# A change to a kernel

A Trainium2 kernel in Tile for eight cores. Each change is traced through the code before it is run; then its result is given, and at the end why.

## The inputs

From the reference program:

~~~python
kernel_name = 'mk_adj_resnorm_d2_adj_r2_045272'
~~~

The reference program's inputs, by name, type and shape, before any split over the cores:

~~~text
x: bfloat16 [4096, 256]
adj: bfloat16 [4096, 4096]
L0_gnn_W: bfloat16 [256, 256]
L0_gnn_b: bfloat16 [256]
L1_gnn_W_sa: bfloat16 [256, 256]
L1_gnn_a_sa: bfloat16 [1, 512]
L1_gnn_W_gcnb: bfloat16 [256, 256]
L1_gnn_b_gcnb: bfloat16 [256]
L1_gnn_Wa: bfloat16 [1, 512]
L1_gnn_ba: bfloat16 [1]
L1_gnn_Wb: bfloat16 [1, 512]
L1_gnn_bb: bfloat16 [1]
~~~

## The kernel

This version passes the check below.

~~~python
import math
from concourse import bass, mybir
from concourse.masks import make_identity
ALU = mybir.AluOpType
AF = mybir.ActivationFunctionType
BF = mybir.dt.bfloat16
F32 = mybir.dt.float32
U16 = mybir.dt.uint16
NEG = -30000.0
R8 = 8
GW = 260
HW = 258
def input_shard_spec():
    c = ("core_a", "core_b", "hbm")
    return {"x": (c, None), "adj": (c, None)}
def kernel(tc, ins, outs):
    nc = tc.nc
    V, S, T, G, SY = nc.vector, nc.scalar, nc.tensor, nc.gpsimd, nc.sync
    out = outs[0].rearrange("(r t p) d -> t p r d", r=8, t=4)
    with (
        tc.sbuf_pool(name="sb", bufs=1) as sb,
        tc.sbuf_pool(name="wk", bufs=2) as wk,
        tc.psum_pool(name="ps", bufs=1) as ps,
    ):
        Y = [sb.tile([128, 8, 256], BF, name=f"Y{t}") for t in range(4)]
        GG = [sb.tile([128, 8, GW], BF, name=f"GG{t}") for t in range(4)]
        HH = [sb.tile([128, 8, HW], BF, name=f"HH{t}") for t in range(4)]
        OO = [sb.tile([128, 8, 256], BF, name=f"OO{t}") for t in range(4)]
        with tc.collective(
            replica_groups=[list(range(8))],
            shared_outs=[t[:] for t in Y + GG + HH + OO],
            sems=16,
        ) as cc:
            def bcast(k, dst, src):
                inc = cc.remote_dma_broadcast_einops(
                    dst[:].bitcast(U16), src.bitcast(U16), remote_sem=cc.sems[k], repeat="R p f -> S p R f"
                )
                cc.wait_inc(cc.sems[k], inc, acquire=[dst[:]])
            A = [sb.tile([128, 4096], BF, name=f"A{t}", tag=f"am{t}") for t in range(4)]
            def load_a(t, h, eng):
                eng.dma_start(
                    out=A[t][:, h * 1024 : (h + 1) * 1024],
                    in_=ins["adj"][t * 128 : (t + 1) * 128, h * 1024 : (h + 1) * 1024],
                )
            x = sb.tile([128, 4, 256], BF, name="x")
            W0 = sb.tile([128, 2, 256], BF, name="W0")
            SY.dma_start(out=x[:], in_=ins["x"].rearrange("(t p) d -> p t d", p=128))
            S.dma_start(out=W0[:], in_=ins["L0_gnn_W"].rearrange("(k p) d -> p k d", p=128))
            for t in range(4):
                for h in range(4):
                    load_a(t, h, SY)
            Wg = sb.tile([128, 2, 259], BF, name="Wg")
            Wh = sb.tile([128, 2, 259], BF, name="Wh")
            b0 = sb.tile([128, 256], BF, name="b0")
            bg = sb.tile([128, 256], BF, name="bg")
            asa = sb.tile([128, 512], BF, name="asa")
            ba = sb.tile([128, 2], BF, name="ba")
            war = sb.tile([8, 128], BF, name="war")
            SY.dma_start(out=b0[:], in_=ins["L0_gnn_b"][:].partition_broadcast(128))
            SY.dma_start(out=Wg[:, :, 0:256], in_=ins["L1_gnn_W_gcnb"].rearrange("(k p) d -> p k d", p=128))
            SY.dma_start(out=Wh[:, :, 0:256], in_=ins["L1_gnn_W_sa"].rearrange("(k p) d -> p k d", p=128))
            SY.dma_start(out=asa[:], in_=ins["L1_gnn_a_sa"].rearrange("o d -> (o d)").partition_broadcast(128))
            SY.dma_start(out=war[0:4, :], in_=ins["L1_gnn_Wa"].rearrange("o (k p) -> (o k) p", p=128))
            SY.dma_start(out=war[4:8, :], in_=ins["L1_gnn_Wb"].rearrange("o (k p) -> (o k) p", p=128))
            SY.dma_start(out=bg[:], in_=ins["L1_gnn_b_gcnb"][:].partition_broadcast(128))
            SY.dma_start(out=ba[:, 0:1], in_=ins["L1_gnn_ba"][:].partition_broadcast(128))
            SY.dma_start(out=ba[:, 1:2], in_=ins["L1_gnn_bb"][:].partition_broadcast(128))
            ident = sb.tile([128, 128], BF, name="ident")
            make_identity(nc, ident[:])
            ones = sb.tile([128, 128], BF, name="ones")
            V.memset(ones[:], 1.0)
            mhalf = sb.tile([128, 1], F32, name="mhalf")
            G.memset(mhalf[:], -0.5)
            ebase = sb.tile([128, 2], F32, name="ebase")
            G.memset(ebase[:, 0:1], math.exp(-0.01))
            G.memset(ebase[:, 1:2], math.exp(0.01))
            xw = sb.tile([128, 4, 256], F32, name="xw")
            for t in range(4):
                pt = ps.tile([128, 2, 128], BF, name="pt", tag="m", bufs=2)
                for k in range(2):
                    T.transpose(pt[:, k, :], x[:, t, k * 128 : (k + 1) * 128], ident[:])
                xT = wk.tile([128, 2, 128], BF, name="xT")
                S.activation(xT[:], pt[:], AF.Copy)
                px = ps.tile([128, 256], F32, name="px", tag="m", bufs=2)
                for k in range(2):
                    T.matmul(px[:], xT[:, k, :], W0[:, k, :], start=k == 0, stop=k == 1)
                y = wk.tile([128, 256], BF, name="y")
                S.activation(y[:], px[:], AF.Copy)
                V.tensor_copy(xw[:, t, :], px[:])
                bcast(t, Y[t], y[:])
            AT = [sb.tile([128, 8, 4, 128], BF, name=f"AT{t}") for t in range(4)]
            dinv = sb.tile([128, 4], F32, name="dinv")
            dg = sb.tile([128, 4, 2], F32, name="dg")
            xwc = sb.tile([128, 4, 256], F32, name="xwc")
            for t in range(4):
                for h in range(4):
                    pt = ps.tile([128, 2, 4, 128], BF, name="ptA", tag="tp", bufs=2)
                    for c in range(8):
                        T.transpose(
                            pt[:, c // 4, c % 4, :],
                            A[t][:, h * 1024 + c * 128 : h * 1024 + (c + 1) * 128],
                            ident[:],
                        )
                    dst = AT[t][:, 2 * h : 2 * h + 2, :, :]
                    if h % 4 == 3:
                        V.tensor_copy(dst, pt[:])
                    else:
                        S.activation(dst, pt[:], AF.Copy)
                for h in range(2):
                    jk = wk.tile([128, 2048], BF, name="jk")
                    V.tensor_scalar(
                        jk[:], A[t][:, h * 2048 : (h + 1) * 2048], 0.0, None,
                        ALU.not_equal, ALU.add, accum_out=dg[:, t, h : h + 1],
                    )
                dm = wk.tile([128, 1], F32, name="dm")
                V.tensor_scalar(dm[:], dg[:, t, 0:1], dg[:, t, 1:2], 1.0, ALU.add, ALU.max)
                rc = dinv[:, t : t + 1]
                V.reciprocal(rc, dm[:])
                r1 = wk.tile([128, 1], F32, name="r1")
                V.tensor_scalar(r1[:], rc, 1.0, None, ALU.add)
                V.scalar_tensor_tensor(xwc[:, t, :], xw[:, t, :], r1[:], b0[:], ALU.mult, ALU.add)
            jv = wk.tile([128, 256], F32, name="jv")
            vv = sb.tile([128, 2, 2], F32, name="vv")
            for s in range(2):
                for k in range(2):
                    V.scalar_tensor_tensor(
                        jv[:], Wh[:, k, 0:256], 1.0, asa[:, s * 256 : (s + 1) * 256],
                        ALU.mult, ALU.mult, accum_out=vv[:, k, s : s + 1],
                    )
            pw = ps.tile([128, 8], BF, name="pw", tag="m", bufs=2)
            T.transpose(pw[:], war[:], ident[0:8, 0:8])
            pwv = pw[:].rearrange("p (m s k) -> p k m s", m=2, s=2, k=2)
            V.tensor_copy(Wg[:, :, 256:258], pwv[:, :, :, 0])
            V.tensor_copy(Wh[:, :, 257:259], pwv[:, :, :, 1])
            V.tensor_copy(Wg[:, :, 258:259], vv[:, :, 1:2])
            V.tensor_copy(Wh[:, :, 256:257], vv[:, :, 0:1])
            vl = sb.tile([128, 2, 128], BF, name="vl")
            for k in range(2):
                V.tensor_scalar(vl[:, k, :], ones[:], vv[:, k, 0:1], -0.99, ALU.mult, ALU.mult)
            baf = sb.tile([128, 2], F32, name="baf")
            V.tensor_copy(baf[:], ba[:])
            x1h = sb.tile([128, 4, 256], F32, name="x1h")
            SL = sb.tile([128, 4, 128], F32, name="SL")
            gate = sb.tile([128, 4, 4], F32, name="gate")
            for i in range(4):
                acc = ps.tile([128, 512], F32, name="acc0", tag="a", bufs=4)
                n = 0
                for t in range(4):
                    for r in range(8):
                        T.matmul(acc[:, 0:256], AT[i][:, r, t, :], Y[t][:, r, :], start=n == 0, stop=n == 31)
                        n += 1
                u = wk.tile([128, 256], F32, name="u")
                V.scalar_tensor_tensor(u[:], acc[:, 0:256], dinv[:, i : i + 1], xwc[:, i, :], ALU.mult, ALU.add)
                u2 = wk.tile([128, 256], F32, name="u2")
                V.scalar_tensor_tensor(u2[:], u[:], 0.0, x[:, i, :], ALU.max, ALU.add)
                st = wk.tile([128, 8], F32, name="st")
                V.bn_stats(st[:, 0:6], u2[:])
                V.bn_aggr(st[:, 6:8], st[:, 0:6])
                ve = wk.tile([128, 1], F32, name="ve")
                V.tensor_scalar(ve[:], st[:, 7:8], 1e-5, None, ALU.add)
                rs = wk.tile([128, 1], F32, name="rs")
                G.tensor_tensor(rs[:], ve[:], mhalf[:], ALU.pow)
                x1b = wk.tile([128, 256], BF, name="x1b")
                V.tensor_scalar(x1b[:], u2[:], st[:, 6:7], rs[:], ALU.subtract, ALU.mult)
                pt = ps.tile([128, 2, 128], BF, name="ptx", tag="m", bufs=2)
                for k in range(2):
                    T.transpose(pt[:, k, :], x1b[:, k * 128 : (k + 1) * 128], ident[:])
                x1T = wk.tile([128, 2, 128], BF, name="x1T")
                V.tensor_copy(x1T[:], pt[:])
                pg = ps.tile([128, 512], F32, name="pg", tag="m", bufs=2)
                for k in range(2):
                    T.matmul(pg[:, 0:259], x1T[:, k, :], Wg[:, k, :], start=k == 0, stop=k == 1)
                gm = wk.tile([128, GW], BF, name="gm")
                V.tensor_copy(gm[:, 0:258], pg[:, 0:258])
                V.tensor_scalar(gm[:, 258:260].bitcast(F32), pg[:, 258:259], -0.99, None, ALU.mult)
                sr = wk.tile([128, 1], F32, name="sr")
                V.tensor_copy(sr[:], pg[:, 258:259])
                bcast(4 + i, GG[i], gm[:])
                ph = ps.tile([128, 512], F32, name="ph", tag="m", bufs=2)
                for k in range(2):
                    T.matmul(ph[:, 0:259], x1T[:, k, :], Wh[:, k, :], start=k == 0, stop=k == 1)
                q = wk.tile([128, 1], F32, name="q")
                G.tensor_tensor(q[:], ebase[:, 0:1], sr[:], ALU.pow)
                hm = wk.tile([128, HW], BF, name="hm")
                V.tensor_scalar(hm[:, 0:256], ph[:, 0:256], q[:], None, ALU.mult)
                V.tensor_copy(hm[:, 256:258], q[:].broadcast_to([128, 2]))
                V.tensor_copy(gate[:, i, 0:3], ph[:, 256:259])
                bcast(8 + i, HH[i], hm[:])
                pl = ps.tile([128, 128], F32, name="pl", tag="m", bufs=2)
                for k in range(2):
                    T.matmul(pl[:], vl[:, k, :], x1T[:, k, :], start=k == 0, stop=k == 1)
                S.activation(SL[:, i, :], pl[:], AF.Copy)
                V.tensor_scalar(x1h[:, i, :], u2[:], st[:, 6:7], rs[:], ALU.subtract, ALU.mult)
            ME = [sb.tile([128, 8, 4, 128], BF, name=f"ME{t}", tag=f"am{t}") for t in range(4)]
            for t in range(4):
                for i in range(4):
                    V.tensor_scalar(ME[t][:, :, i, :], AT[i][:, :, t, :], 0.0, NEG, ALU.is_equal, ALU.mult)
            accA = [ps.tile([128, 512], F32, name=f"accA{i}", tag="a", bufs=4) for i in range(4)]
            n = 0
            for t in range(4):
                for r in range(8):
                    for i in range(4):
                        T.matmul(accA[i][:, 0:258], AT[i][:, r, t, :], GG[t][:, r, 0:258], start=n == 0, stop=n == 31)
                    n += 1
            for t in range(4):
                srv = GG[t][:].bitcast(F32)
                for b in range(4):
                    v = wk.tile([128, 2, 512], F32, name="v", bufs=2)
                    for c in range(2):
                        r = b * 2 + c
                        V.scalar_tensor_tensor(
                            v[:, c, :], SL[:].rearrange("p a b -> p (a b)"), srv[:, r, 129:130],
                            ME[t][:, r].rearrange("p a b -> p (a b)"), ALU.add, ALU.min,
                        )
                    S.activation(ME[t][:, 2 * b : 2 * b + 2].rearrange("p r a b -> p r (a b)"), v[:], AF.Exp)
            gb = sb.tile([128, 4, 256], F32, name="gb")
            eps = sb.tile([128, 4], F32, name="eps")
            ga = sb.tile([128, 4, 2], F32, name="ga")
            for i in range(4):
                G.tensor_tensor(eps[:, i : i + 1], ebase[:, 1:2], gate[:, i, 0:1], ALU.pow)
                z = wk.tile([128, 2], F32, name="z")
                V.tensor_tensor(z[:], accA[i][:, 256:258], gate[:, i, 1:3], ALU.add)
                V.tensor_tensor(z[:], z[:], baf[:], ALU.add)
                th = wk.tile([128, 2], F32, name="th")
                S.activation(th[:], z[:], AF.Tanh, scale=0.5)
                V.tensor_scalar(ga[:, i, :], th[:], 1.0, 0.5, ALU.add, ALU.mult)
                gt = wk.tile([128, 256], F32, name="gt")
                V.tensor_tensor(gt[:], accA[i][:, 0:256], bg[:], ALU.add)
                S.activation(gb[:, i, :], gt[:], AF.Copy, scale=ga[:, i, 1:2])
            def fin(i, acc):
                den = wk.tile([128, 1], F32, name="den")
                V.scalar_tensor_tensor(den[:], eps[:, i : i + 1], 1e-5, acc[:, 256:257], ALU.mult, ALU.add)
                rd = wk.tile([128, 1], F32, name="rd")
                V.reciprocal(rd[:], den[:])
                ca = wk.tile([128, 1], F32, name="ca")
                V.tensor_tensor(ca[:], rd[:], ga[:, i, 0:1], ALU.mult)
                z = wk.tile([128, 256], F32, name="zz")
                V.scalar_tensor_tensor(z[:], acc[:, 0:256], ca[:], gb[:, i, :], ALU.mult, ALU.add)
                S.activation(z[:], z[:], AF.Tanh, scale=0.5)
                u = wk.tile([128, 256], F32, name="uu")
                V.scalar_tensor_tensor(u[:], z[:], 0.5, x1h[:, i, :], ALU.mult, ALU.add)
                st = wk.tile([128, 8], F32, name="st2")
                V.bn_stats(st[:, 0:6], u[:])
                V.bn_aggr(st[:, 6:8], st[:, 0:6])
                ve = wk.tile([128, 1], F32, name="ve2")
                V.tensor_scalar(ve[:], st[:, 7:8], 1e-5, None, ALU.add)
                rs = wk.tile([128, 1], F32, name="rs2")
                G.tensor_tensor(rs[:], ve[:], mhalf[:], ALU.pow)
                o = wk.tile([128, 256], BF, name="o")
                V.tensor_scalar(o[:], u[:], st[:, 6:7], rs[:], ALU.subtract, ALU.mult)
                bcast(12 + i, OO[i], o[:])
                SY.dma_start(out=out[i], in_=OO[i][:])
            accE = [
                ps.tile([128, 512], F32, name=f"accE{i}", tag="tp" if i < 2 else "m", bufs=2)
                for i in range(4)
            ]
            def emm(i, t, r, n):
                T.matmul(accE[i][:, 0:257], ME[t][:, r, i, :], HH[t][:, r, 0:257], start=n == 0, stop=n == 31)
            for n in range(32):
                for i in range(2):
                    emm(i, n // 8, n % 8, n)
            for i in range(2):
                fin(i, accE[i])
            for i in range(2, 4):
                for n in range(32):
                    emm(i, n // 8, n % 8, n)
                fin(i, accE[i])
~~~

## The check

Each version is built for the chip and then run in the instruction-level simulator with its race detector on. The run must end, and the outputs must be finite and agree with the reference within bounds. A version can fail by a data race, a semaphore race, a deadlock, NaN or inf, wrong values, a read of memory that it has not written, or a refusal by the build. The simulator fills memory that was never written with NaN and refuses most reads of bytes that still belong to an earlier tile. Tile gives a tile its slot at its first write; tiles of one tag take their slots in the order in which the code first writes them, while other ready work may be reordered; a deadlock over slots is found when the kernel is built.

## Change 1, to the kernel above

~~~diff
--- before.py
+++ after.py
@@ -3,11 +3,11 @@
 from concourse.masks import make_identity
 ALU = mybir.AluOpType
 AF = mybir.ActivationFunctionType
+ET = mybir.EngineType
 BF = mybir.dt.bfloat16
 F32 = mybir.dt.float32
 U16 = mybir.dt.uint16
 NEG = -30000.0
-R8 = 8
 GW = 260
 HW = 258
 def input_shard_spec():
@@ -17,6 +17,12 @@
     nc = tc.nc
     V, S, T, G, SY = nc.vector, nc.scalar, nc.tensor, nc.gpsimd, nc.sync
     out = outs[0].rearrange("(r t p) d -> t p r d", r=8, t=4)
+    plan = []
+    def at(time):
+        def deco(fn):
+            plan.append((time, len(plan), fn))
+            return fn
+        return deco
     with (
         tc.sbuf_pool(name="sb", bufs=1) as sb,
         tc.sbuf_pool(name="wk", bufs=2) as wk,
@@ -30,70 +36,92 @@
             replica_groups=[list(range(8))],
             shared_outs=[t[:] for t in Y + GG + HH + OO],
             sems=16,
-        ) as cc:
+        ) as cc, tc.manual_schedule(engines={ET.PE, ET.DVE, ET.Activation, ET.Pool}):
             def bcast(k, dst, src):
                 inc = cc.remote_dma_broadcast_einops(
                     dst[:].bitcast(U16), src.bitcast(U16), remote_sem=cc.sems[k], repeat="R p f -> S p R f"
                 )
                 cc.wait_inc(cc.sems[k], inc, acquire=[dst[:]])
             A = [sb.tile([128, 4096], BF, name=f"A{t}", tag=f"am{t}") for t in range(4)]
-            def load_a(t, h, eng):
-                eng.dma_start(
-                    out=A[t][:, h * 1024 : (h + 1) * 1024],
-                    in_=ins["adj"][t * 128 : (t + 1) * 128, h * 1024 : (h + 1) * 1024],
-                )
             x = sb.tile([128, 4, 256], BF, name="x")
             W0 = sb.tile([128, 2, 256], BF, name="W0")
-            SY.dma_start(out=x[:], in_=ins["x"].rearrange("(t p) d -> p t d", p=128))
-            S.dma_start(out=W0[:], in_=ins["L0_gnn_W"].rearrange("(k p) d -> p k d", p=128))
-            for t in range(4):
-                for h in range(4):
-                    load_a(t, h, SY)
             Wg = sb.tile([128, 2, 259], BF, name="Wg")
             Wh = sb.tile([128, 2, 259], BF, name="Wh")
             b0 = sb.tile([128, 256], BF, name="b0")
-            bg = sb.tile([128, 256], BF, name="bg")
             asa = sb.tile([128, 512], BF, name="asa")
-            ba = sb.tile([128, 2], BF, name="ba")
+            brow = sb.tile([1, 258], BF, name="brow")
             war = sb.tile([8, 128], BF, name="war")
+            def load_a(t):
+                for h in range(4):
+                    SY.dma_start(
+                        out=A[t][:, h * 1024 : (h + 1) * 1024],
+                        in_=ins["adj"][t * 128 : (t + 1) * 128, h * 1024 : (h + 1) * 1024],
+                    )
+            SY.dma_start(out=x[:], in_=ins["x"].rearrange("(t p) d -> p t d", p=128))
+            S.dma_start(out=W0[:], in_=ins["L0_gnn_W"].rearrange("(k p) d -> p k d", p=128))
+            load_a(0)
+            load_a(1)
+            SY.dma_start(out=Wh[:, :, 0:256], in_=ins["L1_gnn_W_sa"].rearrange("(k p) d -> p k d", p=128))
+            SY.dma_start(out=asa[:], in_=ins["L1_gnn_a_sa"].rearrange("o d -> (o d)").partition_broadcast(128))
             SY.dma_start(out=b0[:], in_=ins["L0_gnn_b"][:].partition_broadcast(128))
             SY.dma_start(out=Wg[:, :, 0:256], in_=ins["L1_gnn_W_gcnb"].rearrange("(k p) d -> p k d", p=128))
-            SY.dma_start(out=Wh[:, :, 0:256], in_=ins["L1_gnn_W_sa"].rearrange("(k p) d -> p k d", p=128))
-            SY.dma_start(out=asa[:], in_=ins["L1_gnn_a_sa"].rearrange("o d -> (o d)").partition_broadcast(128))
             SY.dma_start(out=war[0:4, :], in_=ins["L1_gnn_Wa"].rearrange("o (k p) -> (o k) p", p=128))
             SY.dma_start(out=war[4:8, :], in_=ins["L1_gnn_Wb"].rearrange("o (k p) -> (o k) p", p=128))
-            SY.dma_start(out=bg[:], in_=ins["L1_gnn_b_gcnb"][:].partition_broadcast(128))
-            SY.dma_start(out=ba[:, 0:1], in_=ins["L1_gnn_ba"][:].partition_broadcast(128))
-            SY.dma_start(out=ba[:, 1:2], in_=ins["L1_gnn_bb"][:].partition_broadcast(128))
+            SY.dma_start(out=brow[:, 0:256], in_=ins["L1_gnn_b_gcnb"][:].unsqueeze(0))
+            SY.dma_start(out=brow[:, 256:257], in_=ins["L1_gnn_ba"][:].unsqueeze(0))
+            SY.dma_start(out=brow[:, 257:258], in_=ins["L1_gnn_bb"][:].unsqueeze(0))
+            load_a(2)
+            load_a(3)
             ident = sb.tile([128, 128], BF, name="ident")
             make_identity(nc, ident[:])
             ones = sb.tile([128, 128], BF, name="ones")
             V.memset(ones[:], 1.0)
             mhalf = sb.tile([128, 1], F32, name="mhalf")
-            G.memset(mhalf[:], -0.5)
+            V.memset(mhalf[:], -0.5)
             ebase = sb.tile([128, 2], F32, name="ebase")
-            G.memset(ebase[:, 0:1], math.exp(-0.01))
-            G.memset(ebase[:, 1:2], math.exp(0.01))
+            V.memset(ebase[:, 0:1], math.exp(-0.01))
+            V.memset(ebase[:, 1:2], math.exp(0.01))
+            warm = sb.tile([128, 1], F32, name="warm")
+            S.activation(warm[:], mhalf[:], AF.Exp)
             xw = sb.tile([128, 4, 256], F32, name="xw")
+            yb = sb.tile([128, 4, 256], BF, name="yb")
+            xT = sb.tile([128, 4, 2, 128], BF, name="xT")
+            px = {}
+            @at(3.0)
+            def _():
+                pt = ps.tile([128, 4, 2, 128], BF, name="ptx0", tag="m", bufs=2)
+                for t in range(4):
+                    for k in range(2):
+                        T.transpose(pt[:, t, k, :], x[:, t, k * 128 : (k + 1) * 128], ident[:])
+                V.tensor_copy(xT[:, 0:2], pt[:, 0:2])
+                S.copy(xT[:, 2:4], pt[:, 2:4])
             for t in range(4):
-                pt = ps.tile([128, 2, 128], BF, name="pt", tag="m", bufs=2)
-                for k in range(2):
-                    T.transpose(pt[:, k, :], x[:, t, k * 128 : (k + 1) * 128], ident[:])
-                xT = wk.tile([128, 2, 128], BF, name="xT")
-                S.activation(xT[:], pt[:], AF.Copy)
-                px = ps.tile([128, 256], F32, name="px", tag="m", bufs=2)
-                for k in range(2):
-                    T.matmul(px[:], xT[:, k, :], W0[:, k, :], start=k == 0, stop=k == 1)
-                y = wk.tile([128, 256], BF, name="y")
-                S.activation(y[:], px[:], AF.Copy)
-                V.tensor_copy(xw[:, t, :], px[:])
-                bcast(t, Y[t], y[:])
+                @at(4.8 + 0.4 * t)
+                def _(t=t):
+                    px[t] = ps.tile([128, 512], F32, name=f"px{t}", tag="a", bufs=4)
+                    for k in range(2):
+                        T.matmul(px[t][:, 0:256], xT[:, t, k, :], W0[:, k, :], start=k == 0, stop=k == 1)
+                    if t % 2 == 0:
+                        V.tensor_copy(yb[:, t, :], px[t][:, 0:256])
+                    else:
+                        S.copy(yb[:, t, :], px[t][:, 0:256])
+                    bcast(t, Y[t], yb[:, t, :])
+                @at(7.2 + 0.4 * t)
+                def _(t=t):
+                    V.tensor_copy(xw[:, t, :], px[t][:, 0:256])
             AT = [sb.tile([128, 8, 4, 128], BF, name=f"AT{t}") for t in range(4)]
             dinv = sb.tile([128, 4], F32, name="dinv")
             dg = sb.tile([128, 4, 2], F32, name="dg")
             xwc = sb.tile([128, 4, 256], F32, name="xwc")
-            for t in range(4):
-                for h in range(4):
+            TR = {
+                (0, 0): 3.9, (0, 1): 6.5, (0, 2): 7.0, (0, 3): 7.6,
+                (1, 0): 10.0, (1, 1): 12.0, (1, 2): 14.0, (1, 3): 16.0,
+                (2, 0): 17.6, (2, 1): 19.2, (2, 2): 20.7, (2, 3): 22.3,
+                (3, 0): 23.9, (3, 1): 25.5, (3, 2): 27.0, (3, 3): 28.6,
+            }
+            for (t, h), tm in TR.items():
+                @at(tm)
+                def _(t=t, h=h):
                     pt = ps.tile([128, 2, 4, 128], BF, name="ptA", tag="tp", bufs=2)
                     for c in range(8):
                         T.transpose(
@@ -102,132 +130,187 @@
                             ident[:],
                         )
                     dst = AT[t][:, 2 * h : 2 * h + 2, :, :]
-                    if h % 4 == 3:
+                    if t == 0 and h in (1, 3):
                         V.tensor_copy(dst, pt[:])
                     else:
-                        S.activation(dst, pt[:], AF.Copy)
+                        S.copy(dst, pt[:])
+            DG = [(9.0, 10.2), (14.6, 16.0), (20.4, 22.0), (25.6, 27.0)]
+            for t in range(4):
                 for h in range(2):
-                    jk = wk.tile([128, 2048], BF, name="jk")
-                    V.tensor_scalar(
-                        jk[:], A[t][:, h * 2048 : (h + 1) * 2048], 0.0, None,
-                        ALU.not_equal, ALU.add, accum_out=dg[:, t, h : h + 1],
-                    )
-                dm = wk.tile([128, 1], F32, name="dm")
-                V.tensor_scalar(dm[:], dg[:, t, 0:1], dg[:, t, 1:2], 1.0, ALU.add, ALU.max)
-                rc = dinv[:, t : t + 1]
-                V.reciprocal(rc, dm[:])
-                r1 = wk.tile([128, 1], F32, name="r1")
-                V.tensor_scalar(r1[:], rc, 1.0, None, ALU.add)
-                V.scalar_tensor_tensor(xwc[:, t, :], xw[:, t, :], r1[:], b0[:], ALU.mult, ALU.add)
-            jv = wk.tile([128, 256], F32, name="jv")
+                    @at(DG[t][h])
+                    def _(t=t, h=h):
+                        jk = wk.tile([128, 2048], BF, name="jk", bufs=1)
+                        V.tensor_scalar(
+                            jk[:], A[t][:, h * 2048 : (h + 1) * 2048], 0.0, None,
+                            ALU.not_equal, ALU.add, accum_out=dg[:, t, h : h + 1],
+                        )
+                @at(DG[t][1] + 0.1)
+                def _(t=t):
+                    dm = wk.tile([128, 1], F32, name="dm")
+                    V.tensor_scalar(dm[:], dg[:, t, 0:1], dg[:, t, 1:2], 1.0, ALU.add, ALU.max)
+                    V.reciprocal(dinv[:, t : t + 1], dm[:])
+                    r1 = wk.tile([128, 1], F32, name="r1")
+                    V.tensor_scalar(r1[:], dinv[:, t : t + 1], 1.0, None, ALU.add)
+                    V.scalar_tensor_tensor(xwc[:, t, :], xw[:, t, :], r1[:], b0[:], ALU.mult, ALU.add)
             vv = sb.tile([128, 2, 2], F32, name="vv")
-            for s in range(2):
+            vl = sb.tile([128, 2, 128], BF, name="vl")
+            @at(18.9)
+            def _():
+                jv = wk.tile([128, 256], F32, name="jv")
+                for s in range(2):
+                    for k in range(2):
+                        V.scalar_tensor_tensor(
+                            jv[:], Wh[:, k, 0:256], 1.0, asa[:, s * 256 : (s + 1) * 256],
+                            ALU.mult, ALU.mult, accum_out=vv[:, k, s : s + 1],
+                        )
+                pw = ps.tile([128, 8], BF, name="pw", tag="m", bufs=2)
+                T.transpose(pw[:], war[:], ident[0:8, 0:8])
+                pwv = pw[:].rearrange("p (m s k) -> p k m s", m=2, s=2, k=2)
+                V.tensor_copy(Wg[:, :, 256:258], pwv[:, :, :, 0])
+                V.tensor_copy(Wh[:, :, 257:259], pwv[:, :, :, 1])
+                V.tensor_copy(Wg[:, :, 258:259], vv[:, :, 1:2])
+                V.tensor_copy(Wh[:, :, 256:257], vv[:, :, 0:1])
                 for k in range(2):
-                    V.scalar_tensor_tensor(
-                        jv[:], Wh[:, k, 0:256], 1.0, asa[:, s * 256 : (s + 1) * 256],
-                        ALU.mult, ALU.mult, accum_out=vv[:, k, s : s + 1],
-                    )
-            pw = ps.tile([128, 8], BF, name="pw", tag="m", bufs=2)
-            T.transpose(pw[:], war[:], ident[0:8, 0:8])
-            pwv = pw[:].rearrange("p (m s k) -> p k m s", m=2, s=2, k=2)
-            V.tensor_copy(Wg[:, :, 256:258], pwv[:, :, :, 0])
-            V.tensor_copy(Wh[:, :, 257:259], pwv[:, :, :, 1])
-            V.tensor_copy(Wg[:, :, 258:259], vv[:, :, 1:2])
-            V.tensor_copy(Wh[:, :, 256:257], vv[:, :, 0:1])
-            vl = sb.tile([128, 2, 128], BF, name="vl")
-            for k in range(2):
-                V.tensor_scalar(vl[:, k, :], ones[:], vv[:, k, 0:1], -0.99, ALU.mult, ALU.mult)
-            baf = sb.tile([128, 2], F32, name="baf")
-            V.tensor_copy(baf[:], ba[:])
+                    V.tensor_scalar(vl[:, k, :], ones[:], vv[:, k, 0:1], -0.99, ALU.mult, ALU.mult)
             x1h = sb.tile([128, 4, 256], F32, name="x1h")
+            x1T = sb.tile([128, 4, 2, 128], BF, name="x1T")
             SL = sb.tile([128, 4, 128], F32, name="SL")
-            gate = sb.tile([128, 4, 4], F32, name="gate")
+            sl = sb.tile([128, 4], F32, name="sl")
+            acc0 = {}
+            L0 = {
+                0: (9.0, 11.0, 13.0, 15.0),
+                1: (16.6, 18.1, 19.7, 21.2),
+                2: (22.8, 24.4, 26.0, 27.5),
+                3: (29.1, 30.2, 31.2, 32.3),
+            }
             for i in range(4):
-                acc = ps.tile([128, 512], F32, name="acc0", tag="a", bufs=4)
-                n = 0
                 for t in range(4):
-                    for r in range(8):
-                        T.matmul(acc[:, 0:256], AT[i][:, r, t, :], Y[t][:, r, :], start=n == 0, stop=n == 31)
-                        n += 1
-                u = wk.tile([128, 256], F32, name="u")
-                V.scalar_tensor_tensor(u[:], acc[:, 0:256], dinv[:, i : i + 1], xwc[:, i, :], ALU.mult, ALU.add)
-                u2 = wk.tile([128, 256], F32, name="u2")
-                V.scalar_tensor_tensor(u2[:], u[:], 0.0, x[:, i, :], ALU.max, ALU.add)
-                st = wk.tile([128, 8], F32, name="st")
-                V.bn_stats(st[:, 0:6], u2[:])
-                V.bn_aggr(st[:, 6:8], st[:, 0:6])
-                ve = wk.tile([128, 1], F32, name="ve")
-                V.tensor_scalar(ve[:], st[:, 7:8], 1e-5, None, ALU.add)
-                rs = wk.tile([128, 1], F32, name="rs")
-                G.tensor_tensor(rs[:], ve[:], mhalf[:], ALU.pow)
-                x1b = wk.tile([128, 256], BF, name="x1b")
-                V.tensor_scalar(x1b[:], u2[:], st[:, 6:7], rs[:], ALU.subtract, ALU.mult)
-                pt = ps.tile([128, 2, 128], BF, name="ptx", tag="m", bufs=2)
-                for k in range(2):
-                    T.transpose(pt[:, k, :], x1b[:, k * 128 : (k + 1) * 128], ident[:])
-                x1T = wk.tile([128, 2, 128], BF, name="x1T")
-                V.tensor_copy(x1T[:], pt[:])
-                pg = ps.tile([128, 512], F32, name="pg", tag="m", bufs=2)
-                for k in range(2):
-                    T.matmul(pg[:, 0:259], x1T[:, k, :], Wg[:, k, :], start=k == 0, stop=k == 1)
-                gm = wk.tile([128, GW], BF, name="gm")
-                V.tensor_copy(gm[:, 0:258], pg[:, 0:258])
-                V.tensor_scalar(gm[:, 258:260].bitcast(F32), pg[:, 258:259], -0.99, None, ALU.mult)
-                sr = wk.tile([128, 1], F32, name="sr")
-                V.tensor_copy(sr[:], pg[:, 258:259])
-                bcast(4 + i, GG[i], gm[:])
-                ph = ps.tile([128, 512], F32, name="ph", tag="m", bufs=2)
-                for k in range(2):
-                    T.matmul(ph[:, 0:259], x1T[:, k, :], Wh[:, k, :], start=k == 0, stop=k == 1)
-                q = wk.tile([128, 1], F32, name="q")
-                G.tensor_tensor(q[:], ebase[:, 0:1], sr[:], ALU.pow)
-                hm = wk.tile([128, HW], BF, name="hm")
-                V.tensor_scalar(hm[:, 0:256], ph[:, 0:256], q[:], None, ALU.mult)
-                V.tensor_copy(hm[:, 256:258], q[:].broadcast_to([128, 2]))
-                V.tensor_copy(gate[:, i, 0:3], ph[:, 256:259])
-                bcast(8 + i, HH[i], hm[:])
-                pl = ps.tile([128, 128], F32, name="pl", tag="m", bufs=2)
-                for k in range(2):
-                    T.matmul(pl[:], vl[:, k, :], x1T[:, k, :], start=k == 0, stop=k == 1)
-                S.activation(SL[:, i, :], pl[:], AF.Copy)
-                V.tensor_scalar(x1h[:, i, :], u2[:], st[:, 6:7], rs[:], ALU.subtract, ALU.mult)
-            ME = [sb.tile([128, 8, 4, 128], BF, name=f"ME{t}", tag=f"am{t}") for t in range(4)]
-            for t in range(4):
-                for i in range(4):
-                    V.tensor_scalar(ME[t][:, :, i, :], AT[i][:, :, t, :], 0.0, NEG, ALU.is_equal, ALU.mult)
-            accA = [ps.tile([128, 512], F32, name=f"accA{i}", tag="a", bufs=4) for i in range(4)]
-            n = 0
+                    @at(L0[i][t])
+                    def _(i=i, t=t):
+                        if t == 0:
+                            acc0[i] = ps.tile([128, 512], F32, name=f"acc0{i}", tag="a", bufs=4)
+                        for r in range(8):
+                            T.matmul(
+                                acc0[i][:, 0:256], AT[i][:, r, t, :], Y[t][:, r, :],
+                                start=t == 0 and r == 0, stop=t == 3 and r == 7,
+                            )
+                st = {}
+                @at(L0[i][3] + 1.1)
+                def _(i=i, d=st):
+                    u = wk.tile([128, 256], F32, name="u")
+                    V.scalar_tensor_tensor(u[:], acc0[i][:, 0:256], dinv[:, i : i + 1], xwc[:, i, :], ALU.mult, ALU.add)
+                    u2 = d["u2"] = wk.tile([128, 256], F32, name="u2")
+                    V.scalar_tensor_tensor(u2[:], u[:], 0.0, x[:, i, :], ALU.max, ALU.add)
+                    s6 = d["s6"] = wk.tile([128, 8], F32, name="s6")
+                    V.bn_stats(s6[:, 0:6], u2[:])
+                    V.bn_aggr(s6[:, 6:8], s6[:, 0:6])
+                    ve = wk.tile([128, 1], F32, name="ve")
+                    V.tensor_scalar(ve[:], s6[:, 7:8], 1e-5, None, ALU.add)
+                    rs = d["rs"] = wk.tile([128, 1], F32, name="rs")
+                    G.tensor_tensor(rs[:], ve[:], mhalf[:], ALU.pow)
+                @at(L0[i][3] + 3.2)
+                def _(i=i, d=st):
+                    x1b = wk.tile([128, 256], BF, name="x1b")
+                    V.tensor_scalar(x1b[:], d["u2"][:], d["s6"][:, 6:7], d["rs"][:], ALU.subtract, ALU.mult)
+                    pt = ps.tile([128, 2, 128], BF, name="ptx", tag="m", bufs=2)
+                    for k in range(2):
+                        T.transpose(pt[:, k, :], x1b[:, k * 128 : (k + 1) * 128], ident[:])
+                    S.copy(x1T[:, i], pt[:])
+                @at(L0[i][3] + 4.4)
+                def _(i=i, d=st):
+                    pg = ps.tile([128, 512], F32, name="pg", tag="m", bufs=2)
+                    for k in range(2):
+                        T.matmul(pg[:, 0:259], x1T[:, i, k, :], Wg[:, k, :], start=k == 0, stop=k == 1)
+                    gm = wk.tile([128, GW], BF, name="gm")
+                    V.tensor_copy(gm[:, 0:258], pg[:, 0:258])
+                    V.tensor_scalar(gm[:, 258:260].bitcast(F32), pg[:, 258:259], -0.99, None, ALU.mult)
+                    bcast(4 + i, GG[i], gm[:])
+                    sr = wk.tile([128, 1], F32, name="sr")
+                    V.tensor_copy(sr[:], pg[:, 258:259])
+                    q = d["q"] = wk.tile([128, 1], F32, name="q")
+                    G.tensor_tensor(q[:], ebase[:, 0:1], sr[:], ALU.pow)
+                @at(L0[i][3] + 5.2)
+                def _(i=i, d=st):
+                    pl = ps.tile([128, 128], F32, name="pl", tag="m", bufs=2)
+                    for k in range(2):
+                        T.matmul(pl[:], vl[:, k, :], x1T[:, i, k, :], start=k == 0, stop=k == 1)
+                    S.copy(SL[:, i, :], pl[:])
+                    ph = ps.tile([128, 512], F32, name="ph", tag="m", bufs=2)
+                    for k in range(2):
+                        T.matmul(ph[:, 0:257], x1T[:, i, k, :], Wh[:, k, 0:257], start=k == 0, stop=k == 1)
+                    V.tensor_scalar(x1h[:, i, :], d["u2"][:], d["s6"][:, 6:7], d["rs"][:], ALU.subtract, ALU.mult)
+                    hm = wk.tile([128, HW], BF, name="hm")
+                    S.activation(hm[:, 0:256], ph[:, 0:256], AF.Copy, scale=d["q"][:])
+                    V.tensor_copy(sl[:, i : i + 1], ph[:, 256:257])
+                    V.tensor_copy(hm[:, 256:258], d["q"][:].broadcast_to([128, 2]))
+                    bcast(8 + i, HH[i], hm[:])
+            ME = {}
+            MT = (21.6, 25.0, 31.8, 36.9)
+            for i in range(4):
+                for t in range(4):
+                    @at((MT[i] if t < 2 else max(MT[i], 31.8)) + 0.05 * t)
+                    def _(i=i, t=t):
+                        if i == 0:
+                            ME[t] = sb.tile([128, 8, 4, 128], BF, name=f"ME{t}", tag=f"am{t}")
+                        V.tensor_scalar(ME[t][:, :, i, :], AT[i][:, :, t, :], 0.0, NEG, ALU.is_equal, ALU.mult)
+            accA = {}
+            tm = 33.4
             for t in range(4):
                 for r in range(8):
-                    for i in range(4):
-                        T.matmul(accA[i][:, 0:258], AT[i][:, r, t, :], GG[t][:, r, 0:258], start=n == 0, stop=n == 31)
-                    n += 1
+                    @at(tm)
+                    def _(t=t, r=r):
+                        for i in range(4):
+                            if t == 0 and r == 0:
+                                accA[i] = ps.tile([128, 512], F32, name=f"accA{i}", tag="a", bufs=4)
+                            T.matmul(
+                                accA[i][:, 0:258], AT[i][:, r, t, :], GG[t][:, r, 0:258],
+                                start=t == 0 and r == 0, stop=False,
+                            )
+                    tm += 0.53
+            @at(tm)
+            def _():
+                for i in range(4):
+                    for k in range(2):
+                        T.matmul(accA[i][:, 256:258], x1T[:, i, k, :], Wh[:, k, 257:259], start=False, stop=False)
+                    T.matmul(accA[i][:, 0:258], ones[0:1, :], brow[:], start=False, stop=True)
+            tmE = tm + 0.8
+            sv = 38.8
             for t in range(4):
-                srv = GG[t][:].bitcast(F32)
-                for b in range(4):
-                    v = wk.tile([128, 2, 512], F32, name="v", bufs=2)
-                    for c in range(2):
-                        r = b * 2 + c
-                        V.scalar_tensor_tensor(
-                            v[:, c, :], SL[:].rearrange("p a b -> p (a b)"), srv[:, r, 129:130],
-                            ME[t][:, r].rearrange("p a b -> p (a b)"), ALU.add, ALU.min,
-                        )
-                    S.activation(ME[t][:, 2 * b : 2 * b + 2].rearrange("p r a b -> p r (a b)"), v[:], AF.Exp)
+                for b in range(2):
+                    @at(sv)
+                    def _(t=t, b=b):
+                        srv = GG[t][:].bitcast(F32)
+                        v = wk.tile([128, 4, 512], F32, name="v", bufs=2)
+                        for c in range(4):
+                            r = b * 4 + c
+                            V.scalar_tensor_tensor(
+                                v[:, c, :], SL[:].rearrange("p a b -> p (a b)"), srv[:, r, 129:130],
+                                ME[t][:, r].rearrange("p a b -> p (a b)"), ALU.add, ALU.min,
+                            )
+                        S.activation(ME[t][:, 4 * b : 4 * b + 4].rearrange("p r a b -> p r (a b)"), v[:], AF.Exp)
+                    sv += 2.6
             gb = sb.tile([128, 4, 256], F32, name="gb")
             eps = sb.tile([128, 4], F32, name="eps")
             ga = sb.tile([128, 4, 2], F32, name="ga")
+            @at(45.0)
+            def _():
+                for i in range(4):
+                    G.tensor_tensor(eps[:, i : i + 1], ebase[:, 1:2], sl[:, i : i + 1], ALU.pow)
             for i in range(4):
-                G.tensor_tensor(eps[:, i : i + 1], ebase[:, 1:2], gate[:, i, 0:1], ALU.pow)
-                z = wk.tile([128, 2], F32, name="z")
-                V.tensor_tensor(z[:], accA[i][:, 256:258], gate[:, i, 1:3], ALU.add)
-                V.tensor_tensor(z[:], z[:], baf[:], ALU.add)
-                th = wk.tile([128, 2], F32, name="th")
-                S.activation(th[:], z[:], AF.Tanh, scale=0.5)
-                V.tensor_scalar(ga[:, i, :], th[:], 1.0, 0.5, ALU.add, ALU.mult)
-                gt = wk.tile([128, 256], F32, name="gt")
-                V.tensor_tensor(gt[:], accA[i][:, 0:256], bg[:], ALU.add)
-                S.activation(gb[:, i, :], gt[:], AF.Copy, scale=ga[:, i, 1:2])
-            def fin(i, acc):
+                @at(tmE + 1 + 0.5 * i)
+                def _(i=i):
+                    th = wk.tile([128, 2], F32, name="th")
+                    S.activation(th[:], accA[i][:, 256:258], AF.Tanh, scale=0.5)
+                    V.tensor_scalar(ga[:, i, :], th[:], 1.0, 0.5, ALU.add, ALU.mult)
+                    S.activation(gb[:, i, :], accA[i][:, 0:256], AF.Copy, scale=ga[:, i, 1:2])
+            accE = {}
+            def emm(i, n):
+                t, r = n // 8, n % 8
+                if n == 0:
+                    accE[i] = ps.tile([128, 512], F32, name=f"accE{i}", tag="tp" if i < 2 else "m", bufs=2)
+                T.matmul(accE[i][:, 0:257], ME[t][:, r, i, :], HH[t][:, r, 0:257], start=n == 0, stop=n == 31)
+            def fin(i):
+                acc = accE[i]
                 den = wk.tile([128, 1], F32, name="den")
                 V.scalar_tensor_tensor(den[:], eps[:, i : i + 1], 1e-5, acc[:, 256:257], ALU.mult, ALU.add)
                 rd = wk.tile([128, 1], F32, name="rd")
@@ -239,29 +322,34 @@
                 S.activation(z[:], z[:], AF.Tanh, scale=0.5)
                 u = wk.tile([128, 256], F32, name="uu")
                 V.scalar_tensor_tensor(u[:], z[:], 0.5, x1h[:, i, :], ALU.mult, ALU.add)
-                st = wk.tile([128, 8], F32, name="st2")
-                V.bn_stats(st[:, 0:6], u[:])
-                V.bn_aggr(st[:, 6:8], st[:, 0:6])
+                s6 = wk.tile([128, 8], F32, name="s62")
+                V.bn_stats(s6[:, 0:6], u[:])
+                V.bn_aggr(s6[:, 6:8], s6[:, 0:6])
                 ve = wk.tile([128, 1], F32, name="ve2")
-                V.tensor_scalar(ve[:], st[:, 7:8], 1e-5, None, ALU.add)
+                V.tensor_scalar(ve[:], s6[:, 7:8], 1e-5, None, ALU.add)
                 rs = wk.tile([128, 1], F32, name="rs2")
                 G.tensor_tensor(rs[:], ve[:], mhalf[:], ALU.pow)
                 o = wk.tile([128, 256], BF, name="o")
-                V.tensor_scalar(o[:], u[:], st[:, 6:7], rs[:], ALU.subtract, ALU.mult)
+                V.tensor_scalar(o[:], u[:], s6[:, 6:7], rs[:], ALU.subtract, ALU.mult)
                 bcast(12 + i, OO[i], o[:])
                 SY.dma_start(out=out[i], in_=OO[i][:])
-            accE = [
-                ps.tile([128, 512], F32, name=f"accE{i}", tag="tp" if i < 2 else "m", bufs=2)
-                for i in range(4)
-            ]
-            def emm(i, t, r, n):
-                T.matmul(accE[i][:, 0:257], ME[t][:, r, i, :], HH[t][:, r, 0:257], start=n == 0, stop=n == 31)
-            for n in range(32):
-                for i in range(2):
-                    emm(i, n // 8, n % 8, n)
-            for i in range(2):
-                fin(i, accE[i])
-            for i in range(2, 4):
+            tm = max(tmE, sv)
+            @at(tm)
+            def _():
                 for n in range(32):
-                    emm(i, n // 8, n % 8, n)
-                fin(i, accE[i])
+                    emm(0, n)
+                    emm(1, n)
+            @at(tm + 0.1)
+            def _():
+                for n in range(32):
+                    emm(2, n)
+                fin(0)
+                fin(1)
+            @at(tm + 0.2)
+            def _():
+                for n in range(32):
+                    emm(3, n)
+                fin(2)
+                fin(3)
+            for _, _, fn in sorted(plan, key=lambda p: (p[0], p[1])):
+                fn()
~~~

### Trace

1. Hunks in order.
 - `ET` is added, `R8` goes, and a `plan` list with `at(time)` collects closures. `tc.manual_schedule` takes PE, DVE, Activation and Pool.
 - Loads: `bg` and `ba` become one row `brow` [1,258], and the DMAs are reordered. The constant memsets move to `V`, and a `warm` Exp is added.
 - Prologue: `xT` and `yb` are held whole. `ptx0` uses tag m, and `px0..3` move to tag a.
 - `TR`, `DG` and `L0` tables: transposes (tag tp), degrees, and layer-0 matmuls (`acc0`, tag a), each with a time.
 - Layer-0 tails in four stages share a dict `st`. `gate` shrinks to `sl`, and `hm` moves to ACT.
 - `ME` is built piecemeal (tag am). `accA` gains a bias row and the gate columns by matmul. `v` grows to four blocks.
 - `emm`, `fin` and a final sorted replay.

2. Does the replay order put any read before its write? Entries sort by `(p[0], p[1])`, so ties go by append order.
 - Start: `ptx0` at 3.0 writes `xT`. `px[t]` at 4.8, 5.2, 5.6, 6.0 reads it. `xw` copies come at 7.2 to 8.4, and the first `xwc` is at 10.3.
 - `AT[0]`: transposes at 3.9, 6.5, 7.0, 7.6; the first `L0` use is 9.0.
 - `AT[1]` ends at 16.0, used at 16.6. `AT[2]` ends at 22.3, used at 22.8. `AT[3]` ends at 28.6, used at 29.1.
 - `Y[t]` is broadcast by 6.0. Each of these writes stands ahead of its read.

3. Are the layer-0 tails in order? For i=0 the base is 15.0: statistics at 16.1, `x1b` at 18.2, `pg` at 19.4, `pl`/`ph` at 20.2.
 - `dinv` and `xwc` for t=0 come at 10.3. For i=1 they come at 16.1 against 22.3, for i=2 at 22.1 against 28.6, for i=3 at 27.1 against 33.4.
 - `Wg[:, :, 256:259]`, the tail of `Wh` and `vl` are written at 18.9, before 19.4 and 20.2.
 - `d=st` binds each iteration's own dict, so `d["q"]` at 20.2 is the tile made at 19.4. `u2` for i=0 dies at 20.2 and i=1 allocates at 22.3, within two slots.

4. Could tag a deadlock? The order of first writes is px0..3, acc00..acc03, accA0..3.
 - `acc0[0]` at 9.0 takes px0's slot, whose last reader is `xw` at 7.2.
 - `accA[3]` at 33.4 takes `acc0[3]`'s slot, whose reader is the tail at 32.3 + 1.1. In doubles this sum rounds to the same value as 33.4, and the tail was appended earlier, so the reader precedes.
 - Even the other order would make PE wait on a DVE read that depends only on older PE work. No cycle is available.

5. Tags m and tp. The first m writes are ptx0, ptx (18.2), pw (18.9), pg (19.4), pl, ph (20.2), then 24.4 onwards for i=1.
 - `pg` waits for ptx0's successor chain: ptx is freed by `S.copy(x1T[:, i], pt[:])` in its own entry. `pl` waits for `pw`, read by the `V` copies at 18.9. `ph` waits for `pg`, whose last reader `V.tensor_copy(sr[:]...)` sits at 19.4.
 - `accE[2]`, `accE[3]` come after the last `ph`, at 37.5, and ptA frees tp at 28.6.
 - All releases lie earlier in the replay. Banks: 4 + 2 + 2 = 8.

6. Tag am: does `ME` overwrite an `A` still needed? `ME[0]` is first written at 21.6; the last `A[0]` reader is `DG` at 10.2. `ME[1]` at 21.65 follows 16.0. `ME[2]` at 31.9 follows 22.3, `ME[3]` at 31.95 follows 28.6.
 - For t=2 the entries of i=0, 1, 2 all have key 31.8 + 0.1. The i=0 entry was appended first, so `ME[t] = sb.tile` runs before the others index the dict.
 - i=3 finishes at 37.05; the first exp at 38.8 reads after it.

7. Do `accA` and the exp loop meet their inputs? `accA` steps from 33.4 by 0.53: t=0 to 37.11, t=1 from 37.64, t=2 from 41.88, t=3 from 46.12. `GG[0..3]` are broadcast at 19.4, 25.6, 31.9 and 36.7.
 - PE meets ptx of i=3 at 35.5, in between, and these wait on DVE work from 33.4 and on a Pool power. `accA` for t=3 follows `pg` of i=3.
 - Exp reads `SL` whole; `SL[:, 3]` is written at 37.5. The `sl` columns finish at 37.5, read at 45.0.
 - The final entry is max(51.16, 59.6) = 59.6, after the last exp at 57.0 and the gates at about 53.7.

8. Is the added accumulation right? `start=t == 0 and r == 0` on columns 0:258 clears the bank and sets those bits. By the Trainium skill's page on PSUM, a matmul without the first flag adds where the bit is set.
 - The two matmuls into 256:258 add x1·Wb, and `ones[0:1, :]` against `brow[:]` is K=1, outputs [128,258], adding b, ba and bb.
 - All 258 `brow` columns are written by three DMAs: 0:256, 256:257, 257:258. `stop=True` arrives last. The result equals the old `accA + gate + baf` and `accA + bg`.

9. PSUM collisions: `V.tensor_copy(xT[:, 0:2], pt[:, 0:2])` and `S.copy(xT[:, 2:4], pt[:, 2:4])` read one bank, as do ACT and DVE on `ph`. The PSUM page makes concurrent reads an error. Each pair reads one tile, and Tile orders same-bank accesses by two engines within a tensor; the manual order names engine order, not removal of semaphores. Nothing printed disables that tracking.

10. Pool in order: do the broadcast waits block a power that a peer needs? Which engine carries `cc.wait_inc` is not printed. If it is Pool, `bcast(4)` precedes `q` at 19.4, but `gm` on every core needs only the earlier `rs`. Every core replays one list, so each wait depends on earlier entries only. Semaphores 0..15 are each used once.

11. New operands: `S.activation(hm..., scale=d["q"][:])` is a [128,1] fp32 scalar, and tanh reads `accA` from PSUM, both allowed to ScalarE. G touches only SBUF: `sr`, `sl`, `ve`. Every matmul writes at most 512 fp32. `V` copies take one PSUM input each.

12. Space: `sb` is about 164.7 kB, and `wk` is about 35 to 36 kB (`v` 16384, `jk` 4096 with one buffer). That is roughly 196 KiB against about 208 KiB usable, so it fits with margin.

13. Weighing: no printed line gives a backward dependency, a wrong value or an illegal operand. The riskiest new access is `accA[3]` taking `acc0[3]`'s bank at 33.4; the tie resolved by `len(plan)` closes it. Remaining doubt lies in the unseen manual-schedule builder. The forecast is a pass.

Verdict before the run: it passes the check (chance of passing: 82 in 100).

### Result

The version passed the check.

## Why change 1 passed

A near version deadlocked:

~~~text
concourse.bass_interp.DeadlockException: Deadlock detected!
Tile ME2_493 (needed by I-494, InstTensorScalarPtr from kernel.py::255) is waiting for a slot of tag 'am2' of pool 'sb' (bufs=1); all of that tag's slots are held by A2_126.
If the tiles on a line above must be live at the same time, raise bufs= for their tag or give some of them another tag.
Core 0, ins I-496, InstTensorScalarPtr from kernel.py::255 deadlocked waiting for instruction I-494, InstTensorScalarPtr from kernel.py::255 to start in instruction I-496
Core 0, ins I-498, InstTensorScalarPtr from kernel.py::143 deadlocked waiting for instruction I-496, InstTensorScalarPtr from kernel.py::255 to start in instruction I-498
[cut]
~~~

From that version to this one:

~~~diff
--- before.py
+++ after.py
@@ -249,5 +249,5 @@
             for i in range(4):
                 for t in range(4):
-                    @at(MT[i] + 0.05 * t)
+                    @at((MT[i] if t < 2 else max(MT[i], 31.8)) + 0.05 * t)
                     def _(i=i, t=t):
                         if i == 0:
~~~

Each `ME[t]` shares the one-slot tag `am{t}` with `A[t]`, so its first write must wait until every reader of `A[t]` is done. That write is a DVE instruction, and `manual_schedule` keeps the listed engines in replay order.

In the near version, `MT[i] + 0.05 * t` put the first write of `ME[2]` at 21.6 + 0.1 = 21.7 and `ME[3]` at 21.75. The second degree pass over `A[2]`, also DVE, stood at `DG[2][1]` = 22.0. The message says ME2 waits for the slot held by A2, the next instruction of the same line waits for I-494, and I-498 waits behind it; I-498 is that degree pass: by the hunk headers line 143 is the `V.tensor_scalar(` that writes `jk`, and the pass at 22.0 is the next DVE entry after `ME[3]`. The slot could be freed only after an instruction queued behind its waiter had run.

The new line `max(MT[i], 31.8)` for t of 2 or 3 moves these writes to 31.9 and 31.95. The last readers of `A[2]` are at 22.0 (DVE) and 22.3 (PE); those of `A[3]` at 27.0 and 28.6. `ME[0]` and `ME[1]` could stay at 21.6 and 21.65, since their `A` readers end at 10.2 and 16.0. The message and the code give the rule: in a fixed order, a reused slot's old readers on the writer's own engine precede its new writer.

On a chip. No chip run of this version is shown, and a pass in the simulator leaves that open.

The trace in hindsight. The forecast was right. Step 6 decided it: its times 21.6 and 21.65, then 31.9 against 22.3 and 31.95 against 28.6, recount correctly and cover the line that differs.

Step 13 is false in "The riskiest new access is `accA[3]`": step 4 found no cycle there in either order, while the near run broke at `ME[2]`, held by `max(MT[i], 31.8)`.

Step 8 is false in "add x1·Wb": `Wh` columns 257:259 take `pwv[:, :, :, 1]`, the second halves of both Wa and Wb.

Step 10 left the engine of `cc.wait_inc` open; by default it executes nothing, holding no engine. Steps 9 and 13 rest on the unprinted scheduler; the pass settles that for the simulator only.

To carry over. When a kernel moves to a hand-given engine order, compare, for each tag with one slot, the time of the new tile's first write with the times of all the old tile's readers, those on the writer's own engine first.
